# A change to a kernel

A Trainium2 kernel in raw Bass. Each change is traced through the code before it is run; then its result is given, and at the end why.

## The inputs

The reference program's inputs, by name, type and shape:

~~~text
x: float32 [4, 256, 256]
ctx_1024: float32 [4, 256, 128]
fside_BxSx2_0: float32 [4, 256, 2]
g_xattn: float32 [1]
g_ffn: float32 [1]
L0_xattn_Wq: float32 [256, 256]
L0_xattn_Wkv: float32 [128, 512]
L0_xattn_Wout: float32 [256, 256]
L0_xattn_bout: float32 [256]
L0_ffn_router_weight: float32 [64, 256]
L0_ffn_gate_up_proj: float32 [64, 256, 192]
L0_ffn_down_proj: float32 [64, 96, 256]
~~~

## The kernel

This version passes the check below. Parts that the changes do not touch are left out, as marked.

~~~python
from contextlib import ExitStack
import concourse.bass as bass
from concourse import mybir
P = 128
F32 = mybir.dt.float32
BF16 = mybir.dt.bfloat16
U32 = mybir.dt.uint32
I32 = mybir.dt.int32
ALU = mybir.AluOpType
ACT = mybir.ActivationFunctionType
AX = mybir.AxisListType
PARTS = 64
PROD = 48
MAXROWS = 50
VCOLS = 32
LAG = 3
DEN = 8
# ... lines 18 to 24 left out
def need(eng, sem, value):
    if isinstance(value, int) and value <= 0:
        return
    eng.wait_ge(sem, value)
def hold(eng, sem, value):
    eng.wait_ge(sem, value)
    eng.nop(nofuse=True)
class Links:
    def __init__(self, eng, sem, base):
        self.eng, self.sem, self.base, self.n = eng, sem, base, 0
    def link(self, ins):
        self.n += 1
        ins.then_inc(self.sem, 1)
        hold(self.eng, self.sem, self.base + self.n)
# ... lines 39 to 41 left out
def flamingo(nc, x, ctx_1024, fside_BxSx2_0, g_xattn, g_ffn, L0_xattn_Wq, L0_xattn_Wkv, L0_xattn_Wout,
             L0_xattn_bout, L0_ffn_router_weight, L0_ffn_gate_up_proj, L0_ffn_down_proj, out):
    B, N, D = x.shape
    CD = ctx_1024.shape[2]
    HD = 8
    H = D // HD
    T = B * N
    NT = T // P
    TB = N // P
    G = H // 4
    E, _, I2 = L0_ffn_gate_up_proj.shape
    I = I2 // 2
    C = P
    DC = D // P
    ROW = D + E + 4
    ID = D + E
    ITEMS = B * G
    SCALE = float(HD) ** -0.5
# ... lines 60 to 63 left out
    xf = x.rearrange("b n d -> (b n) d").rearrange("(t p) d -> p t d", p=P)
    of = out.rearrange("b n d -> (b n) d").rearrange("(t p) d -> p t d", p=P)
    ctxf = ctx_1024.rearrange("b n d -> (b n) d").rearrange("(t p) d -> p t d", p=P)
    posf = fside_BxSx2_0.rearrange("b n d -> (b n) d").rearrange("(t p) d -> p t d", p=P)
# ... lines 68 to 71 left out
    with ExitStack() as ctx:
# ... lines 73 to 83 left out
        def sem(name):
            return ctx.enter_context(nc.semaphore(name))
# ... lines 86 to 93 left out
        qsp = sb("qsp", [P, 2 * TB * H * PARTS], BF16)
        ksp = sb("ksp", [P, 2 * TB * H * PARTS], BF16)
        probs = sb("probs", [P, 2, 4 * 2 * N], F32)
        vaug = sb("vaug", [P, TB, H * VCOLS], F32)
        qk = sb("qk", [P, 4, 4 * N], BF16)
        qm = sb("qm", [P, 2, 2 * N], BF16)
        qsb = sb("qsb", [P, TB * D], F32)
        ksb = sb("ksb", [P, TB * D], F32)
        assert top[0] <= end_of_weights, (top[0], end_of_weights)
        top[0] = end_of_weights
        xall = sb("xall", [P, NT, D], F32)
        identf = sb("identf", [P, P], F32)
        identb = sb("identb", [P, P], BF16)
        before = sb("before", [P, P], BF16)
        onesb = sb("onesb", [P, P], BF16)
        boutg = sb("boutg", [P, D], F32)
        slot0 = sb("slot0", [P, TB * E], F32)
        slot_i = sb("slot_i", [P, TB * E], I32)
        ids = sb("ids", [P, NT], I32)
        half_neg = sb("half_neg", [P, NT], F32)
        gates = sb("gates", [P, 4], F32)
        wrT = sb("wrT", [P, DC, E], F32)
# ... lines 116 to 121 left out
        logit = sb("logit", [P, TB, E], F32)
# ... lines 123 to 127 left out
        zeros = sb("zeros", [P, 2], BF16)
        seen = sb("seen", [P, E], BF16)
# ... lines 130 to 136 left out
        rt = sb("rt", [P, TB * D], F32)
        vstage = sb("vstage", [P, TB, D], F32)
        rt2 = sb("rt2", [P, TB * D], F32)
        rest = sb("rest", [P, TB * D], F32)
        xn = sb("xn", [P, TB, D], F32)
        ctxc = sb("ctxc", [P, TB, CD], F32)
        ctxT = sb("ctxT", [P, N], F32)
        wq = sb("wq", [P, DC * D], F32)
        wkv = sb("wkv", [P, 2 * D], F32)
        otsb = sb("otsb", [P, 2, N], F32)
        attn = sb("attn", [P, TB, D], F32)
        attnT = sb("attnT", [P, DC, N], F32)
        xT = sb("xT", [P, DC, N], F32)
        wout = sb("wout", [P, DC * D], F32)
        pos = sb("pos", [P, NT, 2], F32)
        cosT = sb("cosT", [P, NT, HD], F32)
        sinT = sb("sinT", [P, NT, HD], F32)
        nmax = sb("nmax", [P, 2, TB, 4], F32)
        rden = sb("rden", [P, TB, 4], F32)
        stat1 = sb("stat1", [P, NT, 6], F32)
        mv1 = sb("mv1", [P, NT, 2], F32)
        rstd1 = sb("rstd1", [P, NT], F32)
# ... lines 159 to 170 left out
        fin = [at(f"fin{a}", [P, NT, D], F32, arena + a * NT * D * 4) for a in range(ACCS)]
        ctxall = at("ctxall", [P, NT, CD], F32, late - 4 * NT * CD)
        rw = at("rw", [E, D], F32, late - 4 * NT * CD - 4 * D)
        ang_at = late - 4 * NT * CD - 4 * D - 6 * NT * 4 * 4
        ang, turns, red, cosr, over = (at(f"angle{i}", [P, NT, 4], F32, ang_at + i * NT * 4 * 4) for i in range(5))
        zrow = at("zrow", [P, ROW], F32, (ang_at - 4 * ROW) // 32 * 32)
# ... lines 177 to 181 left out
        psO = psum("psO", [P, 2 * N], F32)
        psX = psum("psX", [P, 2 * N], F32)
        ps_ot = psO[:, N:2 * N]
        bank_xT = [psS[0], psS[1]]
# ... lines 186 to 192 stand in the diff
        acc_done = [sem(f"acc_done{a}") for a in range(ACCS)]
        slots_filled, acc_filled = sem("slots_filled"), sem("acc_filled")
        consts, zrow_ready = sem("consts"), sem("zrow_ready")
        table_links, sin_done, tables = sem("table_links"), sem("sin_done"), sem("tables")
        rw_T, wrT_ready = sem("rw_T"), sem("wrT_ready")
        stats1, rstd1_ready, gates_ready = sem("stats1"), sem("rstd1_ready"), sem("gates_ready")
        stat_links = sem("stat_links")
        xn_ready, ctxc_ready = sem("xn_ready"), sem("ctxc_ready")
# ... lines 201 to 206 stand in the diff
        s_full, max_done, mhi_done, m_ready = sem("s_full"), sem("max_done"), sem("mhi_done"), sem("m_ready")
        t2_full, qm_ready = sem("t2_full"), sem("qm_ready")
        st_full, exp_done, pv_done = sem("st_full"), sem("exp_done"), sem("pv_done")
        ot_ready, rden_done, v_ready = sem("ot_ready"), sem("rden_done"), sem("v_ready")
# ... lines 211 to 222 left out
        fin_in = [sem(f"fin_in{a}") for a in range(ACCS)]
        pool_links = sem("pool_links")
        fin_links, out_ready, out_done = sem("fin_links"), sem("out_ready"), sem("out_done")
        prep = ["ctxT", "xnT", "q", "kv0", "kv1"]
# ... lines 227 to 241 stand in the diff
                return BASE1 + (b - 1) * len(MIDDLE) + MIDDLE.index(name)
            if region == "last":
# ... lines 244 to 250 stand in the diff
                return None
            if g >= back:
                return b, g - back
            return None if region == "first" else (b - 1, g - back + G)
        def regions(eng, body):
            body("first", 0)
            with eng.Fori(1, B - 1) as b:
                body("middle", b)
# ... lines 259 to 277 stand in the diff
            for i in range(4):
                n = E // 4
                sp.dma_start(wd[0:I, i * n:(i + 1) * n, :], wd_src[:, i * n:(i + 1) * n, :]).then_inc(wd_in[i], 16)
            for a in range(ACCS):
                sp.dma_start(acc[a].rearrange("(t p) d -> p t d", p=P),
                             zrow[:, 0:D].unsqueeze(1).to_broadcast([P, NT + 1, D])).then_inc(acc_filled, 16)
            def load_gu(i):
                sp.dma_start(wgu[:, 8 * i:8 * i + 8, :], wgu_src[:, 8 * i:8 * i + 8, :]).then_inc(wgu_in[i], 16)
            for i in range(early // 8):
# ... lines 287 to 293 stand in the diff
            sp.wait_ge(pv_done, ITEMS)
            sp.wait_ge(qm_ready, ITEMS)
            for e in range(LATE, E, CHUNK):
                sp.dma_start(wgu[:, e:e + CHUNK, :], wgu_src[:, e:e + CHUNK, :]).then_inc(wgu_late, 16)
            sp.wait_ge(scattered, 16 * NSC * B)
            def load_slots(e, r):
                sp.dma_start(xe[:, r, :], slots[bass.ds(e * C, C), :]).then_inc(xe_in[r], 16)
            for r in range(RING):
                load_slots(r, r)
            with sp.Fori(1, E // RING) as it:
                for r in range(RING):
                    sp.wait_ge(acc_done[r % ACCS], 16 * ((RING // ACCS) * (it - 1) + r // ACCS + 1))
                    load_slots(it * RING + r, r)
            for a in range(ACCS):
                sp.wait_ge(acc_done[a], 16 * (E // ACCS))
                for h in range(2):
                    sp.dma_start(fin[a][:, h * 4:h * 4 + 4, :],
                                 acc[a].rearrange("(t p) d -> p t d", p=P)[:, h * 4:h * 4 + 4, :]).then_inc(fin_in[a], 16)
            for h in range(2):
                sp.wait_ge(out_ready, h + 1)
                sp.dma_start(of[:, h * 4:h * 4 + 4, :], xall[:, h * 4:h * 4 + 4, :]).then_inc(out_done, 16)
            sp.wait_ge(out_done, 32)
# ... lines 316 to 327 stand in the diff
                tiles = (0,) if half else (1,) if region not in ("pro", "tail") else range(TB)
                if name == "xnT":
                    pe.wait_ge(xn_ready, TB * (b + 2))
                    for t in range(TB):
                        for c in range(DC):
                            last = pe.transpose(psX[:, (c * TB + t) * P:(c * TB + t + 1) * P], xn[:, t, c::DC], identf[:])
                elif name == "ctxT":
                    pe.wait_ge(ctxc_ready, b + 2)
                    for t in range(TB):
                        last = pe.transpose(psX[:, t * P:(t + 1) * P], ctxc[:, t, :], identf[:])
                elif name == "q":
                    for t in tiles:
                        for c in range(DC):
                            last = pe.matmul(psX[:, t * D:(t + 1) * D], xT[:, c, t * P:(t + 1) * P],
                                             wq[:, c * D:(c + 1) * D], start=(c == 0), stop=(c == DC - 1))
# ... lines 343 to 345 left out
                elif name == "attnT":
                    pe.wait_ge(normed, b * G)
# ... lines 348 to 401 left out
            def shifted(b, g, j):
                a, ct = 64 * (j % 2), j // 2
                if j == 0:
                    pe.wait_ge(qm_ready, b * G + g + 1)
# ... lines 406 to 411 left out
            def pv(b, g):
                pe.wait_ge(exp_done, b * H + 4 * g + 4)
# ... lines 414 to 423 left out
            def ot(b, g):
                pe.wait_ge(ot_ready, b * G + g + 1)
# ... lines 426 to 428 left out
            def step(region, b, g):
                one, two, three = (item(region, b, g, back) for back in range(1, LAG + 1))
                new = region != "tail"
                jobs = jobs_at(region, g)
                if new:
                    pe.wait_ge(qk_ready, b * G + g + 1)
                    logits(b, g, 0)
                    logits(b, g, 1)
                if one:
                    if two:
                        pe.wait_ge(qm_ready, two[0] * G + two[1] + 1)
# ... lines 440 to 452 left out
                if new and g == G - 1 and region != "last":
                    t1(b + 1, 0, (b + 1) % 2)
                if jobs[1]:
                    do(region, b, jobs[1])
                if three:
                    pv(*three)
                if two:
                    shifted(*two, 2)
                    shifted(*two, 3)
                if three:
# ... lines 463 to 473 stand in the diff
                    step(region, b, g)
            regions(pe, batch)
            for g in range(LAG):
                step("tail", B, g)
            for name in epi:
                do("tail", B, name)
            pe.wait_ge(psx_free, BASE_TAIL + len(TAIL))
# ... lines 481 to 483 left out
            def to_cols(e, par, r, rounds):
                pe.wait_ge(xe_in[r], 16 * rounds)
                need(pe, xeT_ready, e - 1)
                for c in range(DC):
                    last = pe.transpose(bank_xT[par][:, c * C:(c + 1) * C], xe[:, r, c:D:DC], identf[:])
# ... lines 489 to 496 left out
            def turn_h(e, par):
                pe.wait_ge(h_ready, e + 1)
                need(pe, hT_ready, e - 1)
                pe.transpose(bank_hT[par][0:I, 0:C], hsb[:, par, :], identf[:]).then_inc(hT_full, 1)
# ... lines 501 to 504 left out
            def estep(s, k, it=0):
                first, final = isinstance(s, int) and s < 1, isinstance(s, int) and s > E - 3
# ... lines 507 to 513 left out
                if not first:
# ... lines 515 to 517 left out
                estep(s, s)
            with pe.Fori(0, LOOPS) as it:
                for k in range(3, RING + 3):
                    estep(it * RING + k, k, it)
            for s in range(LOOPS * RING + 3, E + 1):
# ... lines 523 to 537 stand in the diff
                if name in (None, "q_a", "wout_a", "wout", "logit", "rank"):
                    return
                act.wait_ge(psx_full, use(region, b, name) + 1)
                if name in ("xnT", "ynT"):
                    act.copy(xT[:].rearrange("p c n -> p (c n)"), psX[:]).then_inc(psx_free, 1)
                elif name == "ctxT":
                    act.copy(ctxT[:], psX[:, 0:N]).then_inc(psx_free, 1)
                elif name == "q":
                    need(act, q_rot, b + 1)
                    act.copy(qsb[:], psX[:]).then_inc(psx_free, 1)
                elif name in ("kv0", "kv1"):
                    t = int(name[2])
                    need(act, v_ready, b + 1)
                    act.copy(vstage[:, t, :], psX[:, D:2 * D]).then_inc(v_staged, 1)
                    need(act, k_rot, b + 1)
                    act.copy(ksb[:, t * D:(t + 1) * D], psX[:, 0:D]).then_inc(psx_free, 1)
                elif name == "attnT":
                    act.copy(attnT[:].rearrange("p c n -> p (c n)"), psX[:]).then_inc(psx_free, 1)
            def evac_qk(n, slot):
                act.wait_ge(t1_full, n + 1)
                act.copy(qk[:, slot, :], psT1[:]).then_inc(qk_ready, 1)
            def expo(b, g, j):
                act.wait_ge(st_full, b * H + 4 * g + j + 1)
                if j == 0:
                    need(act, pv_done, b * G + g - 1)
                act.activation(probs[:, g % 2, j * 2 * N:(j + 1) * 2 * N], psST[j % 2][:], ACT.Exp,
                               scale=SCALE).then_inc(exp_done, 1)
            def evac_qm(b, g):
                act.wait_ge(t2_full, b * G + g + 1)
                act.copy(qm[:, g % 2, :], psT2[:, 0:2 * N]).then_inc(qm_ready, 1)
            def evac_ot(b, g):
                act.wait_ge(pv_done, b * G + g + 1)
                act.copy(otsb[:, g % 2, :], psO[:, 0:N]).then_inc(ot_ready, 1)
            def copy_v(b):
                act.wait_ge(v_staged, TB * (b + 1))
                act.copy(vaug[:].rearrange("p t (h c) -> p (t h) c", c=VCOLS)[:, :, 0:HD],
                         vstage[:].rearrange("p t (h d) -> p (t h) d", d=HD)).then_inc(v_ready, 1)
# ... lines 575 to 579 left out
            def step(region, b, g):
                one, two, three = (item(region, b, g, back) for back in range(1, LAG + 1))
# ... lines 582 to 590 left out
                if one and qm_by_act(region, g):
                    evac_qm(*one)
# ... lines 593 to 595 left out
                do(region, b, jobs[1])
                if three:
                    evac_ot(*three)
                if new and g == G - 1 and region != "last":
                    evac_qk(b * G + G, 0)
                if new and g == 2:
                    copy_v(b)
                if two:
                    expo(*two, 2)
                    expo(*two, 3)
# ... lines 606 to 614 stand in the diff
                    step(region, b, g)
            regions(act, batch)
            for g in range(LAG):
                step("tail", B, g)
            do("tail", B, "attnT")
            do("tail", B, "ynT")
# ... lines 621 to 625 left out
            def weigh(e, r, rounds):
                act.wait_ge(y_full, e + 1)
                need(act, acc_done[r % ACCS], 16 * ((RING // ACCS) * rounds + r // ACCS))
                act.activation(ye[:, r % ACCS, :], bank_y[r % 2][:, 0:D], ACT.Copy,
                               scale=xe[:, r, bass.ds(D + e, 1)]).then_inc(ye_ready, 1)
# ... lines 631 to 635 left out
            with act.Fori(1, E // RING - 1) as it:
# ... lines 637 to 639 left out
            for r in range(RING):
                e = E - RING + r
                if e + 2 < E:
                    silu(e + 2, r % 2)
# ... lines 644 to 651 stand in the diff
                last = dve.tensor_scalar(a4[:, :, :, f], pos[:], freqs[f], None, ALU.mult)
            LT.link(last)
            LT.link(dve.tensor_scalar(turns[:], ang[:], 1.0 / TWO_PI, MAGIC, ALU.mult, ALU.add))
            LT.link(dve.tensor_scalar(turns[:], turns[:], MAGIC, None, ALU.subtract))
            hi, rest1 = two_part(TWO_PI)
            LT.link(dve.scalar_tensor_tensor(red[:], turns[:], -hi, ang[:], ALU.mult, ALU.add))
            LT.link(dve.scalar_tensor_tensor(red[:], turns[:], -rest1, red[:], ALU.mult, ALU.add))
            LT.link(dve.tensor_scalar(cosr[:], red[:], TWO_PI / 4, None, ALU.add))
            LT.link(dve.tensor_scalar(over[:], cosr[:], PI_F, -TWO_PI, ALU.is_gt, ALU.mult))
# ... lines 661 to 677 stand in the diff
                                  ALU.subtract, ALU.mult).then_inc(xn_ready, 1)
            SPLIT_LINKS = 6
            def split(b, what, part):
                src, dst = (qsb, qsp) if what == "q" else (ksb, ksp)
                size = TB * H * PARTS
                to = dst[:, bass.ds((b % 2) * size, size)].rearrange("p (n r d) -> p n r d", r=PARTS // HD, d=HD)
                v = src[:].rearrange("p (n d) -> p n d", d=HD)
                r = rest[:].rearrange("p (n d) -> p n d", d=HD)
                n = TB * H
                def spread(ap, k):
                    return ap.unsqueeze(2).to_broadcast([P, n, k, HD])
                if part == 0:
                    dve.wait_ge(q_rot if what == "q" else k_rot, b + 1)
                    if what == "q":
                        dve.tensor_copy(to[:, :, PROD // HD, 0:2], zeros[:].unsqueeze(1).to_broadcast([P, n, 2]))
# ... lines 693 to 708 left out
            def row_max(b, g, j):
                dve.wait_ge(s_full, b * H + 4 * g + j + 1)
# ... lines 711 to 714 left out
            def store_max(b, g, part):
# ... lines 716 to 718 left out
                if part == 0:
                    dve.wait_ge(max_done, b * H + 4 * g + 4)
                    dve.tensor_copy(to[:, :, :, PROD], nmax[:, g % 2]).then_inc(mhi_done, 1)
                else:
                    dve.wait_ge(mhi_done, b * G + g + 1)
                    dve.tensor_tensor(to[:, :, :, PROD + 1], nmax[:, g % 2], to[:, :, :, PROD],
                                      ALU.subtract).then_inc(m_ready, 1)
            def norm(b, g):
                o = ps_ot.rearrange("p (t j c) -> p t j c", t=TB, j=4)
                dve.wait_ge(ot_turned, b * G + g + 1)
                dve.reciprocal(rden[:], o[:, :, :, DEN]).then_inc(rden_done, 1)
                dve.wait_ge(rden_done, b * G + g + 1)
                dve.tensor_tensor(attn[:, :, g * 32:(g + 1) * 32].rearrange("p t (j d) -> p t j d", d=HD),
                                  o[:, :, :, 0:HD], rden[:].unsqueeze(3).to_broadcast([P, TB, 4, HD]),
                                  ALU.mult).then_inc(normed, 1)
            def evac_qm(b, g):
                dve.wait_ge(t2_full, b * G + g + 1)
                dve.tensor_copy(qm[:, g % 2, :], psT2[:, 0:2 * N]).then_inc(qm_ready, 1)
            LN_LINKS, ROUTE_LINKS = 2, 10
            def residual(region, b, part):
                n = use(region, b, "wout")
                mine = xall[:, bass.ds((b - 1) * TB, TB), :]
                if part == 0:
                    dve.wait_ge(biased, b)
                    dve.wait_ge(psx_full, n + 1)
                    dve.scalar_tensor_tensor(mine, psX[:].rearrange("p (t d) -> p t d", t=TB), gates[:, 2:3], mine,
                                             ALU.mult, ALU.add).then_inc(psx_free, 1)
# ... lines 746 to 756 left out
                else:
                    dve.wait_ge(ln_links, (b - 1) * LN_LINKS + 2)
                    dve.tensor_scalar(mv2[:, :, 1], mv2[:, :, 1], 1e-5, None, ALU.add).then_inc(stats2, 1)
            def second_norm(b, t):
                dve.wait_ge(rstd2_ready, b)
                need(dve, scattered, 16 * NSC * (b - 1))
                dve.tensor_scalar(rows[:, t, 0:D], xall[:, bass.ds((b - 1) * TB + t, 1), :].rearrange("p a d -> p (a d)"),
                                  mv2[:, t, 0:1], rstd2[:, t:t + 1], ALU.subtract, ALU.mult).then_inc(y_ready, 1)
            def choose(region, b, part):
                n = use(region, b, "logit")
                links = (b - 1) * ROUTE_LINKS
                if part == 0:
                    dve.wait_ge(psx_full, n + 1)
                    dve.tensor_copy(logit[:].rearrange("p t e -> p (t e)"), psX[:, 0:TB * E]).then_inc(psx_free, 1)
# ... lines 771 to 775 left out
                elif part == 2:
                    dve.wait_ge(route_links, links + 1)
                    dve.tensor_scalar(nbest[:], best[:, :, 0], -1.0, None, ALU.mult).then_inc(nbest_ready, 1)
# ... lines 779 to 781 left out
                elif part == 3:
                    dve.wait_ge(route_links, links + 2)
                    dve.tensor_tensor(chosen[:], cut[:], logit[:], ALU.not_equal).then_inc(route_links, 1)
                else:
                    dve.wait_ge(route_links, links + 3)
                    dve.tensor_copy(chosenb[:], chosen[:]).then_inc(chosen_ready, 1)
            def weigh_choice(b, part):
                links = (b - 1) * ROUTE_LINKS
                if part == 0:
                    dve.wait_ge(expl_ready, b)
                    dve.tensor_tensor(wbuf[:], expl[:], chosen[:], ALU.mult).then_inc(route_links, 1)
                elif part == 1:
                    dve.wait_ge(route_links, links + 4)
                    dve.tensor_reduce(wsum[:], wbuf[:], AX.X, ALU.add).then_inc(route_links, 1)
                elif part == 2:
                    dve.wait_ge(route_links, links + 5)
                    dve.reciprocal(wrec[:], wsum[:]).then_inc(route_links, 1)
                else:
                    dve.wait_ge(route_links, links + 6)
                    dve.tensor_tensor(rows[:, :, D:ID], wbuf[:], wrec[:].unsqueeze(2).to_broadcast([P, TB, E]), ALU.mult)
            def place_choice(region, b):
                n = use(region, b, "rank")
                links = (b - 1) * ROUTE_LINKS
                dve.wait_ge(psx_full, n + 1)
                rank = psX[:, 0:TB * E].rearrange("p (t e) -> p t e", t=TB)
                dve.tensor_scalar(drop[:], rank, float(C), 2.0 * E * C, ALU.is_ge, ALU.mult)
                dve.tensor_tensor(place[:], rank, slot0[:].rearrange("p (t e) -> p t e", t=TB), ALU.add).then_inc(route_links, 1)
                dve.wait_ge(route_links, links + 7)
                dve.tensor_tensor(place[:], place[:], drop[:], ALU.max).then_inc(psx_free, 1)
                dve.wait_ge(psx_free, n + 1)
                dve.scalar_tensor_tensor(place[:], place[:], 1.0, chosen[:], ALU.add, ALU.mult).then_inc(route_links, 1)
                hold(dve, route_links, links + 8)
                for t in range(TB):
                    last = dve.max(best8[:, t, :], place[:, t, :])
                last.then_inc(route_links, 1)
                dve.tensor_tensor(seen[:], seen[:], chosenb[:, 0, :], ALU.add).then_inc(route_links, 1)
                dve.wait_ge(route_links, links + 9)
                dve.tensor_scalar(idx[:], best8[:], 1.0, None, ALU.subtract).then_inc(idx_ready, 1)
                dve.wait_ge(route_links, links + 10)
                dve.tensor_tensor(seen[:], seen[:], chosenb[:, 1, :], ALU.add).then_inc(seen_done, 1)
            BESIDE = {0: (["n0"], [], ["n1"], [], []),
# ... lines 823 to 831 stand in the diff
                            normalise(b + 1, part)
                        elif kind in "qk":
                            split(b + 1, kind, part)
                    if region in ("middle", "last"):
                        if kind == "r":
                            residual(region, b, part)
                        elif kind == "y":
                            second_norm(b, part)
                        elif kind == "c":
# ... lines 841 to 846 stand in the diff
                if new:
                    row_max(b, g, 0)
                beside(region, b, g, 0)
                if new:
                    row_max(b, g, 1)
                if one and not qm_by_act(region, g):
                    evac_qm(*one)
# ... lines 854 to 858 left out
                    row_max(b, g, 3)
                if new:
                    store_max(b, g, 0)
                beside(region, b, g, 3)
# ... lines 863 to 881 stand in the diff
            regions(dve, batch)
            for g in range(LAG):
                step("tail", B, g)
            for part in range(4):
                residual("tail", B, part)
            for t in range(TB):
                second_norm(B, t)
            for part in range(5):
                choose("tail", B, part)
            for part in range(4):
                weigh_choice(B, part)
            place_choice("tail", B)
            def evac_xT(e, par):
                dve.wait_ge(xeT_full, e + 1)
                need(dve, gu_full, e - 1)
                dve.tensor_copy(xeT[:, par, :], bank_xT[par][:, 0:DC * C]).then_inc(xeT_ready, 1)
            def times_up(e, par):
                dve.wait_ge(sg_ready, e + 1)
                need(dve, hT_full, e - 1)
                dve.tensor_tensor(hsb[:, par, :], bank_gu[par][:, I:I2], sg[:, par, :], ALU.mult).then_inc(h_ready, 1)
            def evac_hT(e, par):
                dve.wait_ge(hT_full, e + 1)
                need(dve, y_full, e - 1)
                dve.tensor_copy(hT[0:I, par, :], bank_hT[par][0:I, 0:C]).then_inc(hT_ready, 1)
# ... lines 906 to 916 left out
            with dve.Fori(0, LOOPS) as it:
# ... lines 918 to 921 left out
            L = Links(dve, fin_links, 0)
            for a in range(ACCS):
                dve.wait_ge(fin_in[a], 32)
                for h in range(2):
                    mine = xall[:, 4 * h:4 * h + 4, :]
                    last = dve.scalar_tensor_tensor(mine, fin[a][:, 4 * h:4 * h + 4, :], gates[:, 3:4], mine,
                                                    ALU.mult, ALU.add)
                    if a == ACCS - 1:
                        last.then_inc(out_ready, 1)
                if a < ACCS - 1:
# ... lines 932 to 973 stand in the diff
                    need(pool, k_rot, b + 1)
# ... lines 975 to 995 stand in the diff
            def scatter(b):
                need(pool, scattered, 16 * NSC * (b - 1))
                hold(pool, rows_ready, b)
                pool.tensor_copy(rows[:, :, ID].bitcast(I32), ids[:, bass.ds((b - 1) * TB, TB)]).then_inc(rows_ready, 1)
                pool.wait_ge(rows_ready, b + 1)
                hold(pool, idx_ready, b)
                for t in range(TB):
                    for k in range(TOPK):
                        pool.indirect_dma_start(out=slots, out_offset=bass.IndirectOffsetOnAxis(ap=idx[:, t, k:k + 1], axis=0),
                                                in_=rows[:, t, :], in_offset=None, bounds_check=E * C - 1,
                                                oob_is_err=False).then_inc(scattered, 16)
            def bias(b):
# ... lines 1008 to 1019 stand in the diff
                    rotate(region, b, "q")
                    rotate(region, b, "k")
                    bias(b + 1)
                if region != "first":
# ... lines 1024 to 1030 left out
            def add_rows(e, r, rounds):
                pool.wait_ge(ye_ready, e + 1)
                hold(pool, acc_done[r % ACCS], 16 * ((RING // ACCS) * rounds + r // ACCS))
                pool.indirect_dma_start(out=acc[r % ACCS],
                                        out_offset=bass.IndirectOffsetOnAxis(ap=xe[:, r, ID:ID + 1].bitcast(U32), axis=0),
                                        in_=ye[:, r % ACCS, :], in_offset=None, bounds_check=T + P - 1, oob_is_err=True,
                                        compute_op=ALU.add).then_inc(acc_done[r % ACCS], 16)
# ... lines 1038 to 1059 left out
~~~

## The check

Each version is built for the chip and then run in the instruction-level simulator with its race detector on. The run must end, and the outputs must be finite and agree with the reference within bounds. A version can fail by a data race, a semaphore race, a deadlock, NaN or inf, wrong values, a read of memory that it has not written, or a refusal by the build. The simulator fills memory that was never written with NaN and refuses most reads of bytes that still belong to an earlier tile. The race detector takes semaphore waits and drains, with what follows from them, as order. Queue order serves between TensorE's matmuls and transposes, except in the row-tile case below; on another engine it does not order a compute instruction's write after an earlier compute instruction's read, whatever the distance. It also counts as data races, when nothing orders them, two engines on one PSUM bank and 32-partition quadrant, reads included; two matmuls from different row tiles of one tiling mode into one bank and quadrant; and two Pool instructions in which different Q7 cores both read or both write the same 16 partitions, the cores being counted from each operand's start partition. A wait on an engine's compute instruction covers its earlier compute instructions. Most reads of SBUF or PSUM bytes last written under another tensor's name are refused, padding included.

## Change 1, to the kernel above

~~~diff
--- before.py
+++ after.py
@@ -186,7 +186,9 @@
         bank_gu = [psST[0], psST[1]]
         bank_hT = [psO, psX]
         bank_y = [psT1[:, :].bitcast(F32), psT2[:, :].bitcast(F32)]
-        x_in, ctx_in, small_in, wproj_in = sem("x_in"), sem("ctx_in"), sem("small_in"), sem("wproj_in")
+        x_in, x_rest_in, ctx_in, ctx_rest_in = sem("x_in"), sem("x_rest_in"), sem("ctx_in"), sem("ctx_rest_in")
+        pos_in, small_in = sem("pos_in"), sem("small_in")
+        wkv_in, wq_in, wout_in = sem("wkv_in"), sem("wq_in"), sem("wout_in")
         wd_in = [sem(f"wd_in{i}") for i in range(4)]
         wgu_in = [sem(f"wgu_in{i}") for i in range(LATE // 8)]
         wgu_late = sem("wgu_late")
@@ -201,6 +203,7 @@
         psx_full, psx_free = sem("psx_full"), sem("psx_free")
         v_staged = sem("v_staged")
         q_rot, k_rot, rope_links = sem("q_rot"), sem("k_rot"), sem("rope_links")
+        turn_links = sem("turn_links")
         split_links, split_done = sem("split_links"), sem("split_done")
         pads = sem("pads")
         t1_full, qk_ready = sem("t1_full"), sem("qk_ready")
@@ -227,15 +230,16 @@
         SLOT = {0: ("ctxT", None, "xnT"), 1: ("q_a", None, "q"), 2: (None, None, "kv0"), 3: ("kv1", "attnT", "wout_a"),
                 4: ("wout", None, None), 5: (None, None, "ynT"), 6: ("logit", None, None), 7: ("rank", None, None)}
         epi = ["attnT", "wout", "ynT", "logit", "rank"]
-        def jobs_of(names):
-            return [name for g in range(G) for name in SLOT[g] if name in names]
-        FIRST, MIDDLE, LAST, TAIL = jobs_of(prep), jobs_of(prep + epi), jobs_of(epi), epi
+        SLOT_LAST = {3: (None, "attnT", "wout_a"), 4: ("wout", None, None), 5: ("ynT", None, "logit"), 6: (None, None, "rank")}
+        def jobs_of(names, slot):
+            return [name for g in range(G) for name in slot.get(g, ()) if name in names]
+        FIRST, MIDDLE, LAST, TAIL = jobs_of(prep, SLOT), jobs_of(prep + epi, SLOT), jobs_of(epi, SLOT_LAST), epi
         BASE1 = len(prep) + len(FIRST)
         BASE_LAST = BASE1 + (B - 2) * len(MIDDLE)
         BASE_TAIL = BASE_LAST + len(LAST)
         def use(region, b, name):
             if region == "pro":
-                return prep.index(name)
+                return ["ctxT", "kv0", "kv1", "xnT", "q"].index(name)
             if region == "first":
                 return len(prep) + FIRST.index(name)
             if region == "middle":
@@ -244,7 +248,9 @@
                 return BASE_LAST + LAST.index(name)
             return BASE_TAIL + TAIL.index(name)
         def jobs_at(region, g):
-            has = {"first": prep, "middle": prep + epi, "last": epi, "tail": []}[region]
+            if region in ("last", "tail"):
+                return SLOT_LAST.get(g, (None,) * 3) if region == "last" else (None,) * 3
+            has = prep if region == "first" else prep + epi
             return [n if n and n.removesuffix("_a") in has else None for n in SLOT[g]]
         def item(region, b, g, back):
             if region == "tail" and g >= back:
@@ -259,19 +265,34 @@
             body("last", B - 1)
         def qm_by_act(region, g):
             return g >= 4 and region != "tail"
+        def turn(eng, b, what, one, other, links, n):
+            buf, done = (qsb, q_rot) if what == "q" else (ksb, k_rot)
+            v = buf[:].rearrange("p (t h d) -> p t h d", t=TB, d=HD)
+            pairs = buf[:].rearrange("p (t h f a) -> p t h f a", t=TB, h=H, a=2)
+            crossed = other.rearrange("p (t h f a) -> p t h f a", t=TB, h=H, a=2)
+            c = cosT[:, bass.ds(b * TB, TB), :].unsqueeze(2).to_broadcast([P, TB, H, HD])
+            eng.tensor_tensor(one.rearrange("p (t h d) -> p t h d", t=TB, d=HD), v, c, ALU.mult)
+            for o in range(2):
+                s = sinT[:, bass.ds(b * TB, TB), o::2].unsqueeze(2).to_broadcast([P, TB, H, HD // 2])
+                last = eng.tensor_tensor(crossed[:, :, :, :, o], pairs[:, :, :, :, 1 - o], s, ALU.mult)
+            last.then_inc(links, 1)
+            hold(eng, links, n)
+            eng.tensor_tensor(buf[:], one, other, ALU.add).then_inc(done, 1)
         block = ctx.enter_context(nc.Block())
         @block.sync
         def _(sp):
-            sp.dma_start(xall[:], xf).then_inc(x_in, 16)
-            sp.dma_start(pos[:], posf).then_inc(small_in, 16)
-            sp.dma_start(wq[:], L0_xattn_Wq.rearrange("(p c) n -> p (c n)", c=DC)).then_inc(wproj_in, 16)
-            sp.dma_start(ctxall[:], ctxf).then_inc(ctx_in, 16)
-            sp.dma_start(wkv[:], L0_xattn_Wkv).then_inc(wproj_in, 16)
+            sp.dma_start(xall[:, 0:TB, :], xf[:, 0:TB, :]).then_inc(x_in, 16)
+            sp.dma_start(ctxall[:, 0:TB, :], ctxf[:, 0:TB, :]).then_inc(ctx_in, 16)
+            sp.dma_start(pos[:], posf).then_inc(pos_in, 16)
+            sp.dma_start(wkv[:], L0_xattn_Wkv).then_inc(wkv_in, 16)
+            sp.dma_start(wq[:], L0_xattn_Wq.rearrange("(p c) n -> p (c n)", c=DC)).then_inc(wq_in, 16)
+            sp.dma_start(xall[:, TB:NT, :], xf[:, TB:NT, :]).then_inc(x_rest_in, 16)
+            sp.dma_start(ctxall[:, TB:NT, :], ctxf[:, TB:NT, :]).then_inc(ctx_rest_in, 16)
             sp.dma_start(rw[:], L0_ffn_router_weight).then_inc(small_in, 16)
             sp.dma_start(gates[:, 0:1], g_xattn.partition_broadcast(P)).then_inc(small_in, 16)
             sp.dma_start(gates[:, 1:2], g_ffn.partition_broadcast(P)).then_inc(small_in, 16)
-            sp.dma_start(wout[:], L0_xattn_Wout.rearrange("(p c) n -> p (c n)", c=DC)).then_inc(wproj_in, 16)
-            sp.dma_start(boutg[:], L0_xattn_bout.partition_broadcast(P)).then_inc(wproj_in, 16)
+            sp.dma_start(boutg[:], L0_xattn_bout.partition_broadcast(P)).then_inc(small_in, 16)
+            sp.dma_start(wout[:], L0_xattn_Wout.rearrange("(p c) n -> p (c n)", c=DC)).then_inc(wout_in, 16)
             sp.wait_ge(zrow_ready, 1)
             sp.dma_start(slots.rearrange("(e c) r -> c e r", c=C),
                          zrow[:].unsqueeze(1).to_broadcast([P, E, ROW])).then_inc(slots_filled, 16)
@@ -287,7 +308,7 @@
                 load_gu(i)
             sp.wait_ge(ctxc_ready, B)
             sp.wait_ge(wrT_ready, 1)
-            sp.wait_ge(tables, 1)
+            sp.wait_ge(sin_done, 1)
             sp.wait_ge(slots_filled, 16)
             sp.wait_ge(acc_filled, 16 * ACCS)
             load_gu(early // 8)
@@ -316,12 +337,8 @@
         @block.tensor
         def _(pe):
             pe.wait_ge(consts, 1)
-            pe.wait_ge(small_in, 64)
             def bank_x(region, b, name):
                 need(pe, psx_free, use(region, b, name))
-            for c in range(DC):
-                last = pe.transpose(psO[:, c * E:(c + 1) * E], rw[:, c::DC], identf[0:E, 0:E])
-            last.then_inc(rw_T, 1)
             def do(region, b, name):
                 name, _, half = name.partition("_")
                 bank_x(region, b, name)
@@ -463,11 +480,20 @@
                     ot(*three)
                 if jobs[2]:
                     do(region, b, jobs[2])
-            pe.wait_ge(wproj_in, 64)
+            do("pro", -1, "ctxT")
+            pe.wait_ge(wkv_in, 16)
+            do("pro", -1, "kv0")
+            do("pro", -1, "kv1")
+            do("pro", -1, "xnT")
+            pe.wait_ge(wq_in, 16)
+            do("pro", -1, "q")
+            pe.wait_ge(small_in, 64)
+            for c in range(DC):
+                last = pe.transpose(psO[:, c * E:(c + 1) * E], rw[:, c::DC], identf[0:E, 0:E])
+            last.then_inc(rw_T, 1)
             pe.wait_ge(wrT_ready, 1)
-            for name in prep:
-                do("pro", -1, name)
-            pe.wait_ge(pads, 3)
+            pe.wait_ge(wout_in, 16)
+            pe.wait_ge(pads, 2)
             t1(0, 0, 0)
             def batch(region, b):
                 for g in range(G):
@@ -523,15 +549,6 @@
                 estep(s, s)
         @block.scalar
         def _(act):
-            act.wait_ge(small_in, 64)
-            act.wait_ge(tables, 1)
-            c2 = cosT[:].rearrange("p t (f a) -> p t f a", a=2)
-            s2 = sinT[:].rearrange("p t (f a) -> p t f a", a=2)
-            act.activation(c2[:, :, :, 0], cosr[:], ACT.Sin)
-            act.activation(c2[:, :, :, 1], cosr[:], ACT.Sin)
-            act.activation(s2[:, :, :, 1], red[:], ACT.Sin)
-            act.activation(s2[:, :, :, 0], red[:], ACT.Sin, scale=-1.0).then_inc(sin_done, 1)
-            act.activation(gates[:, 2:4], gates[:, 0:2], ACT.Tanh).then_inc(gates_ready, 1)
             def take_ctx(b):
                 act.copy(ctxc[:], ctxall[:, bass.ds(b * TB, TB), :]).then_inc(ctxc_ready, 1)
             def do(region, b, name):
@@ -606,9 +623,20 @@
                 do(region, b, jobs[2])
             act.wait_ge(ctx_in, 16)
             take_ctx(0)
-            act.wait_ge(pads, 3)
-            for name in prep:
+            for name in ("ctxT", "kv0", "kv1"):
                 do("pro", -1, name)
+            act.wait_ge(tables, 1)
+            c2 = cosT[:].rearrange("p t (f a) -> p t f a", a=2)
+            s2 = sinT[:].rearrange("p t (f a) -> p t f a", a=2)
+            act.activation(c2[:, :, :, 0], cosr[:], ACT.Sin)
+            act.activation(c2[:, :, :, 1], cosr[:], ACT.Sin)
+            act.activation(s2[:, :, :, 1], red[:], ACT.Sin)
+            act.activation(s2[:, :, :, 0], red[:], ACT.Sin, scale=-1.0).then_inc(sin_done, 1)
+            do("pro", -1, "xnT")
+            do("pro", -1, "q")
+            act.wait_ge(small_in, 64)
+            act.activation(gates[:, 2:4], gates[:, 0:2], ACT.Tanh).then_inc(gates_ready, 1)
+            act.wait_ge(ctx_rest_in, 16)
             evac_qk(0, 0)
             def batch(region, b):
                 for g in range(G):
@@ -644,8 +672,18 @@
                 weigh(e, r, E // RING - 1)
         @block.vector
         def _(dve):
+            LS = Links(dve, stat_links, 0)
+            def statistics(tiles):
+                for t in tiles:
+                    last = dve.bn_stats(stat1[:, t, :], xall[:, t, :])
+                LS.link(last)
+                for t in tiles:
+                    last = dve.bn_aggr(mv1[:, t, :], stat1[:, t, :])
+                last.then_inc(stats1, 1)
+            dve.wait_ge(x_in, 16)
+            statistics(range(TB))
             LT = Links(dve, table_links, 0)
-            dve.wait_ge(small_in, 64)
+            dve.wait_ge(pos_in, 16)
             freqs = [10000.0 ** (-f / HALF) for f in range(HALF)]
             a4 = ang[:].rearrange("p t (a f) -> p t a f", f=HALF)
             for f in range(HALF):
@@ -661,17 +699,6 @@
             LT.link(dve.tensor_tensor(cosr[:], cosr[:], over[:], ALU.add))
             LT.link(dve.tensor_scalar(cosr[:], cosr[:], PI_F, -PI_F, ALU.min, ALU.max))
             dve.tensor_scalar(red[:], red[:], PI_F, -PI_F, ALU.min, ALU.max).then_inc(tables, 1)
-            dve.wait_ge(rw_T, 1)
-            dve.tensor_copy(wrT[:].rearrange("p c e -> p (c e)"), psO[:, 0:DC * E]).then_inc(wrT_ready, 1)
-            dve.wait_ge(x_in, 16)
-            with dve.Fori(0, NT) as t:
-                dve.bn_stats(stat1[:, bass.ds(t, 1), :].rearrange("p a s -> p (a s)"),
-                             xall[:, bass.ds(t, 1), :].rearrange("p a d -> p (a d)")).then_inc(stat_links, 1)
-            dve.wait_ge(stat_links, NT)
-            for t in range(NT):
-                last = dve.bn_aggr(mv1[:, t, :], stat1[:, t, :])
-            last.then_inc(stats1, 1)
-            dve.wait_ge(rstd1_ready, 1)
             def normalise(b, t):
                 dve.tensor_scalar(xn[:, t, :], xall[:, bass.ds(b * TB + t, 1), :].rearrange("p a d -> p (a d)"),
                                   mv1[:, bass.ds(b * TB + t, 1), 0], rstd1[:, bass.ds(b * TB + t, 1)],
@@ -823,9 +850,12 @@
                       4: (["q0"], ["r0"], ["r1"], ["r2"], ["r3"]),
                       5: (["y0"], ["y1"], ["q1"], ["q2"], ["q3"]),
                       6: (["k0"], ["c0"], ["c1", "k1"], ["c2"], ["c3", "c4"]),
-                      7: (["k2", "w0"], ["k3", "w1"], ["w2"], ["w3"], [])}
+                      7: (["k2", "w0"], ["k3", "w1"], ["w2"], ["w3"], ["p0"])}
+            BESIDE_LAST = {4: (["r0"], ["r1"], ["r2"], ["r3"], ["y0", "y1"]),
+                           6: (["c0"], ["c1"], ["c2"], ["c3"], ["c4"]),
+                           7: (["w0"], ["w1"], ["w2", "w3", "p0"], [], [])}
             def beside(region, b, g, where):
-                for name in BESIDE.get(g, [[]] * 5)[where]:
+                for name in (BESIDE_LAST if region == "last" else BESIDE).get(g, [[]] * 5)[where]:
                     kind, part = name[0], int(name[1])
                     if region in ("first", "middle"):
                         if kind == "n":
@@ -841,6 +871,8 @@
                             choose(region, b, part)
                         elif kind == "w":
                             weigh_choice(b, part)
+                        elif kind == "p":
+                            place_choice(region, b)
             def step(region, b, g):
                 one, three = item(region, b, g, 1), item(region, b, g, LAG)
                 new = region != "tail"
@@ -863,19 +895,25 @@
                 if new:
                     store_max(b, g, 1)
                 beside(region, b, g, 4)
-                if g == 7 and region in ("middle", "last"):
-                    place_choice(region, b)
                 if g == LAG and region in ("middle", "last"):
                     dve.wait_ge(psx_full, use(region, b, "attnT") + 1)
                 if three:
                     norm(*three)
+            dve.wait_ge(rstd1_ready, 1)
             for t in range(TB):
                 normalise(0, t)
-            dve.wait_ge(gates_ready, 1)
-            dve.wait_ge(pads, 3)
+            dve.wait_ge(x_rest_in, 16)
+            statistics(range(TB, NT))
+            dve.wait_ge(sin_done, 1)
+            dve.wait_ge(psx_free, use("pro", -1, "q") + 1)
+            turn(dve, 0, "q", rest[:], probs[:, 0, 0:TB * D], turn_links, 1)
+            dve.wait_ge(pads, 2)
             for what in ("q", "k"):
                 for part in range(4):
                     split(0, what, part)
+            dve.wait_ge(rw_T, 1)
+            dve.tensor_copy(wrT[:].rearrange("p c e -> p (c e)"), psO[:, 0:DC * E]).then_inc(wrT_ready, 1)
+            dve.wait_ge(rstd1_ready, 2)
             def batch(region, b):
                 for g in range(G):
                     step(region, b, g)
@@ -932,42 +970,41 @@
                     L.link(last)
         @block.gpsimd
         def _(pool):
-            pool.memset(zrow[:], 0.0).then_inc(pool_links, 1)
-            pool.wait_ge(pool_links, 1)
+            LP = Links(pool, pool_links, 0)
+            LP.link(pool.memset(zrow[:], 0.0))
             pool.iota(zrow[:, ID:ID + 1].bitcast(I32), [[0, 1]], base=T, channel_multiplier=1).then_inc(zrow_ready, 1)
-            pool.memset(identf[:], 0.0).then_inc(pool_links, 1)
-            pool.memset(before[:], 0.0).then_inc(pool_links, 1)
-            pool.wait_ge(pool_links, 3)
-            pool.affine_select(out=identf[:], in_=identf[:], compare_op=ALU.not_equal, fill=1.0, base=0,
-                               pattern=[[-1, P]], channel_multiplier=1).then_inc(pool_links, 1)
+            pool.memset(before[:], 0.0)
+            LP.link(pool.memset(identf[:], 0.0))
+            LP.link(pool.affine_select(out=identf[:], in_=identf[:], compare_op=ALU.not_equal, fill=1.0, base=0,
+                                       pattern=[[-1, P]], channel_multiplier=1))
+            pool.tensor_copy(identb[:], identf[:]).then_inc(consts, 1)
+            pool.memset(half_neg[:], -0.5)
+            q16 = qsp[:].rearrange("p (n r) -> p n r", r=PARTS)
+            k16 = ksp[:].rearrange("p (n r) -> p n r", r=PARTS)
+            LP.link(pool.memset(q16[:, :, PROD:PARTS].bitcast(F32), 0.0))
+            def root1(tiles, n):
+                pool.wait_ge(stats1, n)
+                LP.link(pool.tensor_scalar(rstd1[:, tiles], mv1[:, tiles, 1], 1e-5, None, ALU.add))
+                pool.tensor_tensor(rstd1[:, tiles], rstd1[:, tiles], half_neg[:, tiles], ALU.pow).then_inc(rstd1_ready, 1)
+            root1(slice(0, TB), 1)
+            pool.memset(k16[:, :, MAXROWS:PARTS].bitcast(F32), 0.0)
+            pool.memset(k16[:, :, PROD:MAXROWS], 1.0).then_inc(pads, 1)
+            pool.wait_ge(sin_done, 1)
+            pool.wait_ge(psx_free, use("pro", -1, "kv1") + 1)
+            turn(pool, 0, "k", rt[:], rt2[:], rope_links, 1)
+            LP.link(pool.memset(vaug[:], 0.0))
+            pool.memset(vaug[:].rearrange("p t (h c) -> p (t h) c", c=VCOLS)[:, :, DEN:DEN + 1], 1.0).then_inc(pads, 1)
+            root1(slice(TB, NT), 2)
             pool.affine_select(out=before[:], in_=before[:], compare_op=ALU.is_ge, fill=1.0, base=0,
                                pattern=[[-1, P]], channel_multiplier=1)
             pool.memset(onesb[:], 1.0)
-            pool.memset(seen[:], 0.0)
             pool.memset(zeros[:], 0.0)
-            pool.memset(half_neg[:], -0.5)
-            pool.wait_ge(pool_links, 4)
-            pool.tensor_copy(identb[:], identf[:]).then_inc(consts, 1)
-            q16 = qsp[:].rearrange("p (n r) -> p n r", r=PARTS)
-            k16 = ksp[:].rearrange("p (n r) -> p n r", r=PARTS)
-            pool.memset(q16[:, :, PROD:PARTS].bitcast(F32), 0.0).then_inc(pads, 1)
-            pool.memset(k16[:, :, MAXROWS:PARTS].bitcast(F32), 0.0)
-            pool.memset(k16[:, :, PROD:MAXROWS], 1.0).then_inc(pads, 1)
-            pool.memset(vaug[:], 0.0).then_inc(pool_links, 1)
-            pool.wait_ge(pool_links, 5)
-            pool.memset(vaug[:].rearrange("p t (h c) -> p (t h) c", c=VCOLS)[:, :, DEN:DEN + 1], 1.0).then_inc(pads, 1)
+            LP.link(pool.memset(seen[:], 0.0))
             pool.iota(ids[:], [[P, NT]], base=0, channel_multiplier=1)
-            pool.iota(slot_i[:], [[0, TB], [C, E]], base=0, channel_multiplier=0).then_inc(pool_links, 1)
-            pool.wait_ge(pool_links, 6)
-            pool.tensor_copy(slot0[:], slot_i[:]).then_inc(pool_links, 1)
+            LP.link(pool.iota(slot_i[:], [[0, TB], [C, E]], base=0, channel_multiplier=0))
+            pool.tensor_copy(slot0[:], slot_i[:])
             pool.memset(rows[:, :, ID:ROW], 0.0).then_inc(rows_ready, 1)
-            pool.wait_ge(stats1, 1)
-            pool.tensor_scalar(rstd1[:], mv1[:, :, 1], 1e-5, None, ALU.add).then_inc(pool_links, 1)
-            pool.wait_ge(pool_links, 8)
-            pool.tensor_tensor(rstd1[:], rstd1[:], half_neg[:], ALU.pow).then_inc(rstd1_ready, 1)
-            pool.wait_ge(sin_done, 1)
             def rotate(region, b, what):
-                buf, done = (qsb, q_rot) if what == "q" else (ksb, k_rot)
                 if what == "k":
                     pool.wait_ge(q_rot, b + 2)
                 else:
@@ -975,21 +1012,7 @@
                 hold(pool, psx_free, use(region, b, "q" if what == "q" else "kv1") + 1)
                 if what == "q":
                     hold(pool, split_done, 2 * b + 2)
-                L = Links(pool, rope_links, (b + 1) * 2 + (0 if what == "q" else 1))
-                n = [P, TB, H, HD]
-                v = buf[:].rearrange("p (t h d) -> p t h d", t=TB, d=HD)
-                a = rt[:].rearrange("p (t h d) -> p t h d", t=TB, d=HD)
-                c = cosT[:, bass.ds((b + 1) * TB, TB), :].unsqueeze(2).to_broadcast(n)
-                v2 = buf[:].rearrange("p (t h f a) -> p t (h f) a", t=TB, h=H, a=2)
-                r2 = rt2[:].rearrange("p (t h f a) -> p t (h f) a", t=TB, h=H, a=2)
-                pool.tensor_tensor(a, v, c, ALU.mult)
-                for o in range(2):
-                    s = sinT[:, bass.ds((b + 1) * TB, TB), o::2].unsqueeze(2).to_broadcast([P, TB, H, HD // 2])
-                    vo = buf[:].rearrange("p (t h f a) -> p t h f a", t=TB, h=H, a=2)[:, :, :, :, 1 - o]
-                    ro = rt2[:].rearrange("p (t h f a) -> p t h f a", t=TB, h=H, a=2)[:, :, :, :, o]
-                    last = pool.tensor_tensor(ro, vo, s, ALU.mult)
-                L.link(last)
-                pool.tensor_tensor(buf[:], rt[:], rt2[:], ALU.add).then_inc(done, 1)
+                turn(pool, b + 1, what, rt[:], rt2[:], rope_links, 2 * b + (2 if what == "q" else 3))
             def root(b):
                 pool.wait_ge(stats2, b)
                 pool.tensor_tensor(rstd2[:], mv2[:, :, 1], half_neg[:, 0:TB], ALU.pow).then_inc(rstd2_ready, 1)
@@ -1008,12 +1031,8 @@
                 hold(pool, xn_ready, TB * (b + 1))
                 mine = xall[:, bass.ds(b * TB, TB), :]
                 pool.tensor_tensor(mine, mine, boutg[:].unsqueeze(1).to_broadcast([P, TB, D]), ALU.add).then_inc(biased, 1)
-            rotate("pro", -1, "q")
-            rotate("pro", -1, "k")
             pool.wait_ge(gates_ready, 1)
-            pool.wait_ge(wproj_in, 64)
-            pool.tensor_scalar(boutg[:], boutg[:], gates[:, 2:3], None, ALU.mult).then_inc(pool_links, 1)
-            pool.wait_ge(pool_links, 9)
+            LP.link(pool.tensor_scalar(boutg[:], boutg[:], gates[:, 2:3], None, ALU.mult))
             bias(0)
             def batch(region, b):
                 if region != "last":
~~~

### Trace

1. The hunks in order.
 - Semaphores: `x_in`, `ctx_in`, `small_in` and `wproj_in` are divided into nine; `turn_links` is new.
 - `SLOT_LAST`, `jobs_of(names, slot)`, the "pro" order in `use` and `jobs_at` change the order of the `psX` jobs.
 - New helper `turn` (qsb/ksb, cosT, sinT, two scratch operands, a link semaphore).
 - SP: loads split and reordered; `tables` wait becomes `sin_done`.
 - PE: the rw transposes into psO move behind the prologue jobs; order ctxT, kv0, kv1, xnT, q; `pads` 3 becomes 2.
 - ACT: the Sin and Tanh work moves between the prologue copies.
 - DVE: `statistics` in two parts before and after the tables; wrT copy moved behind the splits; DVE turns q itself with `rest` and `probs`.
 - DVE: `BESIDE_LAST`, and `place_choice` as kind "p".
 - Pool: setup reordered around `root1`, the k turn and `pads`; `rotate` uses `turn`; the `boutg` wait is dropped.

2. Prologue use counts. psX uses are ctxT 0, kv0 1, kv1 2, xnT 3, q 4, in `use`, in PE's calls and in ACT's calls (ctxT, kv0, kv1, then xnT, q). PE's `need(psx_free, use)` and ACT's `psx_full, use + 1` advance together. Pool waits `psx_free` 3 before turning k, DVE waits 5 before turning q. `len(prep)` is still 5, so FIRST begins at 5. The counts close.

3. Input loads. `small_in` has rw, two gates and boutg: 4 × 16 = 64, the value PE and ACT wait for. Does Pool read boutg unguarded, its `wproj_in` wait being gone? It waits `gates_ready` 1, and ACT raises that after `act.wait_ge(small_in, 64)`. Closed. PE waits `wkv_in`, `wq_in` and `wout_in` at 16 each before first use. ACT's `take_ctx(0)` reads tiles 0:TB under `ctx_in`, and later batches come after `ctx_rest_in`.

4. Statistics. `statistics(range(TB))` covers tiles 0 and 1 under `x_in`; the links at 1 and then 2 cover both bn_stats groups. The second part follows `x_rest_in`. Pool's `root1(slice(0, TB), 1)` writes `rstd1` 0:TB and raises `rstd1_ready` to 1; `root1(slice(TB, NT), 2)` raises it to 2. DVE waits 1 before `normalise(0, t)` and 2 before batches. Could Pool hang on `stats1` 2? DVE issues that part before anything that needs `pads`. No cycle there.

5. The q turn on DVE. `rest[:]` and `probs[:, 0, 0:TB*D]` take the products, `turn_links` 1 covers all three, then qsb is written and `q_rot` becomes 1. The operands are SBUF float32, legal on VectorE. The scratch of size 512 fits the 2048 columns of probs. The in-place write of qsb follows reads covered by the hold. Pool's k turn uses `rt` and `rt2`, disjoint from these; its link is 1, and the later calls give `2 * b + 2` = 2 and 3 for b = 0, as `rope_links` counts.

6. PSUM. The rw transposes write psO, DVE copies it, and PE waits `wrT_ready` 1 before `t1` and any pv. Is the wait circular? PE raises `rw_T` after q without needing DVE's splits; DVE splits need `pads` 2 from Pool, whose chain needs kv1 and Sin only. ACT's Sin needs `tables`, which DVE raises before its normalise wait. No deadlock.

7. Pads. Old increments were q16, k16 and vaug, three. Now q16 is `LP.link(...)`, k16 gives `pads` 1 and the vaug ones give `pads` 2. A wait on Pool's later instruction covers q16. The count matches, but what else did the old wait cover? In the old Pool stream `onesb`, `seen`, `zeros`, `half_neg`, `identb` all preceded the first `pads` increment. In the new stream `half_neg` and `identb` still do. `before` is now finished, and `onesb`, `zeros`, `seen`, `ids`, `slot_i` set, after the second `pads` increment:
 `pool.memset(vaug...[DEN:DEN + 1], 1.0).then_inc(pads, 1)`, `root1(slice(TB, NT), 2)`, affine_select on before, `memset(onesb)`, `memset(zeros)`.

8. Who reads `zeros`? `split(b, "q", 0)` does `dve.tensor_copy(to[:, :, PROD // HD, 0:2], zeros[:]...)`. The first call is `split(0, "q", 0)` in the DVE prologue. Waits before it, from `rstd1_ready` on and the `stat_links` one apart: `rstd1_ready` 1, `x_rest_in`, `sin_done` 1, `psx_free` 5, `turn_links` 1, `pads` 2, `q_rot` 1.
 - `rstd1_ready` 1 comes from the first `root1`, earlier in Pool's stream than the zeros memset.
 - `pads` 2 is also earlier, by three Pool steps plus the second root.
 - `q_rot` 1 is raised by DVE itself.
 - `sin_done`, `psx_free` and the loads come from ACT and DMA, none of which waits for that memset.
 The wait `dve.wait_ge(rstd1_ready, 2)` stands after all eight splits, and it too precedes the zeros memset in Pool's order. So nothing printed orders Pool's write of `zeros` against DVE's read.

9. Could the memset land first by timing anyway? Pool's remaining work after `pads` 2 is the tensor_scalar with its hold, the pow, affine_select, memset of onesb and then zeros, while DVE goes straight to the tensor_copy. The read most likely comes first and gets NaN fill for rows 48 and 49 of q; the memset then overwrites bytes whose read is unordered. By either timing the pair is unordered. The Trainium skill's overview says engines run in parallel and synchronise only through semaphores, so no queue order helps across Pool and DVE.

10. Other moved setup. `seen` and `slot0` are read by DVE in `place_choice`, after `residual` part 0 has waited for `biased`, which Pool raises behind them; this closes. `before` and `onesb` are read by the rank matmuls, whose lines are left out; DVE's chain through `biased` precedes the choice.

11. `SLOT_LAST`. LAST is attnT, wout, ynT, logit, rank; r0–r3 run at g=4, y0/y1 at its end, PE's ynT at g=5, c0–c4 at g=6, PE's rank at the end of g=6, p0 at g=7. Each producer precedes its consumer. `place_choice` in the middle batches stays at the end of g=7, as `where` 4.

12. Weighing. Counts, loads, turns and the last-batch order hold. The memset of `zeros` was moved behind the last `pads` increment, and DVE's first q split reads it with no ordering wait. The unordered pair exists on every schedule. On the likely schedule the read also finds never-written bytes, so a NaN or unwritten-read report is the rival symptom; the data race is certain and ranks first. The forecast is a data race on `zeros` between Pool and DVE.

Verdict before the run: it fails with a data race (chance of passing: 5 in 100).

### Result

The version read memory that it had not written, or went out of bounds.

~~~text
RuntimeError: Attempt to read data for sbuf tensor zeros_83 (id: 40) accessed memory that's uninitialized
~~~

## Trying a fix

Steps 7 and 8 found this fault: the message's `zeros_83` is `zeros`, read by `split(0, "q", 0)` before Pool's memset, now behind the second `pads` increment. The id 40 is only the tensor's identifier. The memset must precede the increment that `dve.wait_ge(pads, 2)` counts.

~~~diff
--- before.py
+++ after.py
@@ -980,4 +980,5 @@
             pool.tensor_copy(identb[:], identf[:]).then_inc(consts, 1)
             pool.memset(half_neg[:], -0.5)
+            pool.memset(zeros[:], 0.0)
             q16 = qsp[:].rearrange("p (n r) -> p n r", r=PARTS)
             k16 = ksp[:].rearrange("p (n r) -> p n r", r=PARTS)
@@ -999,5 +1000,4 @@
                                pattern=[[-1, P]], channel_multiplier=1)
             pool.memset(onesb[:], 1.0)
-            pool.memset(zeros[:], 0.0)
             LP.link(pool.memset(seen[:], 0.0))
             pool.iota(ids[:], [[P, NT]], base=0, channel_multiplier=1)
~~~

The memset of `zeros` now precedes the `LP.link` on `q16` and both `pads` increments, so `dve.wait_ge(pads, 2)` covers it before the first split. No semaphore count or space total changes. `seen`, `slot0`, `before` and `onesb` stay ordered through `biased`, as far as the printed lines show. The remaining risk is a fault hidden behind this one, chiefly the new last-batch order: `r0` waits for `wout` before `row_max(b, 4, 1)`, and PE's lines there are left out. Chance of passing: 83 in 100.

The patched version passed the check.

The run confirms that the moved memset removes the refused read and that no second fault in the change fails the check; the patched version was not run on a chip. The worry over `r0` and `row_max(b, 4, 1)` rested on left-out lines and did not come true. The patch cures the fault: both `pads` increments now follow the write. It gives up only the late place of one Pool memset.

## Why change 1 failed

Two rules of the check decide the case: a read like this copy's of memory never written is refused, and a wait on an engine's compute instruction covers its earlier compute instructions, not its later ones. In the earlier kernel the `zeros` memset stood before all three `pads` increments, so `dve.wait_ge(pads, 3)` covered it.

A chip can be harmed too: engines meet only through semaphores, so stale SBUF bytes can replace the zeros in columns 48 and 49 of every group in batch 0's half of `qsp`. Neither that nor its effect on the outputs was tried on a chip.

The trace in hindsight. Steps 7 and 8 reached the cause; step 12 chose the wrong symptom. It ranked the race first because "The unordered pair exists on every schedule". Step 9 had already found that "The read most likely comes first". A race report needs both accesses, while the uninitialized read stops the run at the first one. The four Pool instructions between the last `pads` increment and the memset, against a DVE copy that has no wait left on Pool, pointed to that order. Step 9's "NaN fill" also undersold the rival, since the simulator refused the read.

Step 6's "whose chain needs kv1 and Sin only" leaves out Pool's wait for `stats1` 1 in the first `root1`; DVE raises that before the tables, so no deadlock follows. The finding is untouched. The patched version has neither the unwritten read nor the unordered pair on `zeros`.

To carry over. When setup writes are reordered around a shared readiness semaphore, list every buffer the old count covered and check that each write still precedes the awaited increment or that another wait orders it before its reader, as `biased` does for `seen` and `slot0`. If the reader is likely to run before the buffer's first write, forecast the unwritten read ahead of the race.
